# A change to a kernel

A Trainium2 kernel in raw Bass. Each change is traced through the code before it is run; then its result is given, and at the end why.

## The inputs

From the reference program:

~~~python
kernel_name = 'mk_vit_tower_d1_tok_img1024_r4_1ee65d'
~~~

The reference program's inputs, by name, type and shape:

~~~text
x: float32 [16, 3, 96, 96]
L0_tok_W: float32 [768, 256]
L0_tok_b: float32 [256]
L0_tok_cls_token: float32 [1, 1, 256]
L0_tok_pos_embedding: float32 [1, 37, 256]
L0_tok_gamma: float32 [256]
L0_tok_beta: float32 [256]
L0_attn_Wq: float32 [256, 256]
L0_attn_Wkv_short: float32 [256, 512]
L0_attn_Wkv_long: float32 [256, 512]
L0_attn_Wo: float32 [256, 256]
L0_attn_mix_weight: float32 []
L0_attn_decay_factor: float32 []
L0_ffn_expert_sel: float32 [32, 256]
L0_ffn_keys: float32 [32, 256, 128]
L0_ffn_values: float32 [32, 128, 256]
~~~

## The kernel

This version passes the check below. Parts that the changes do not touch are left out, as marked.

~~~python
from contextlib import ExitStack
import concourse.bass as bass
from concourse import mybir
F32 = mybir.dt.float32
F32R = mybir.dt.float32r
BF16 = mybir.dt.bfloat16
ALU = mybir.AluOpType
ACT = mybir.ActivationFunctionType
AX = mybir.AxisListType
P = 128
EPS = 1e-5
HEADS = 16
TOP = 4
Q, KS, VS, KL, VL, WO = range(6)
def vit_tower(nc, x, tok_w, tok_b, cls_token, pos, gamma, beta, wq, wkv_short, wkv_long, wo,
              mix_weight, decay_factor, expert_sel, keys, values, out):
    B, C, IMG, _ = x.shape
    PATCH = 16
    G = IMG // PATCH
    N = G * G + 1
    T = B * N
    D = tok_w.shape[1]
    DK = D // P
    KT = tok_w.shape[0] // P
    BH = B * G
    E, _, F = keys.shape
    HD = D // HEADS
    HH = P // HD
    HQ = HH * N
    HALF = T // 2
    BHALF = B // 2
    N2 = 2 * N
    TILES = [(t, min(P, T - t)) for t in range(0, T, P)]
    NT = len(TILES)
    LAST = TILES[-1][1]
    RING = 4
    AHEAD = 8
    assert HEADS == B and F == P and HQ == HALF and C * 2 == KT and T % 2 == 0 and HALF % 2 == 0
    with ExitStack() as ctx:
        def sb(name, shape, dt=F32, to=ctx):
            return to.enter_context(nc.sbuf_tensor(name, shape, dt))
        def sem(name):
            return ctx.enter_context(nc.semaphore(name))
# ... lines 44 to 94 left out
        o_part = sb("o_part", [P, DK, N])
        ot = sb("ot", [P, DK, T])
        o_split = [sb(f"o_{p}", [P, DK, T], F32R) for p in ("hi", "lo")]
        h2 = sb("h2", [P, NT, D])
        gate_e = sb("gate_e", [E, T])
# ... lines 100 to 105 left out
        gate_all = sb("gate_all", [P, RING, T])
        relu_h = sb("relu_h", [P, AHEAD, T])
        hg_f = sb("hg_f", [P, 2, T])
        hs = [sb(f"hs_{p}", [P, 2, T], F32R) for p in ("hi", "lo")]
        ps = ctx.enter_context(nc.psum_tensor("ps", [P, 8, 512], F32))
        v_dram = nc.dram_tensor("v_rows", [T, 2, D], F32, kind="Internal").ap()
        g_dram = nc.dram_tensor("gate_rows", [E, T], F32, kind="Internal").ap()
# ... lines 113 to 135 left out
        qk_done, qk_out_act, qk_out_dve = sem("qk_done"), sem("qk_out_act"), sem("qk_out_dve")
        v_done, v_out = sem("v_done"), [sem("v_out0"), sem("v_out1")]
        v_stored = [sem("v_stored0"), sem("v_stored1")]
        v_loaded = [sem("v_loaded0"), sem("v_loaded1")]
        k_copied, q_masked = sem("k_copied"), sem("q_masked")
        s_done, s_biased = sem("s_done"), sem("s_biased")
        bias_spread, bias_kept = sem("bias_spread"), sem("bias_kept")
        max_done, sub_done, exp_done, sum_done, inv_done = (
            sem(s) for s in ("max_done", "sub_done", "exp_done", "sum_done", "inv_done"))
        p_scaled, p_turned, p_copied, pv_done, half_out, o_out = (
            sem(s) for s in ("p_scaled", "p_turned", "p_copied", "pv_done", "half_out", "o_out"))
        s_cleared = sem("s_cleared")
        o_hi, o_lo, wo_done = sem("o_hi"), sem("o_lo"), sem("wo_done")
        h2_ready, x2_turned, x2_hi, x2_lo = sem("h2_ready"), sem("x2_turned"), sem("x2_hi"), sem("x2_lo")
        logit_done, gate_exp, gate_top, gate_back, gate_out, gate_stored = (
            sem(s) for s in ("logit_done", "gate_exp", "gate_top", "gate_back",
                             "gate_out", "gate_stored"))
        k_split, v_split = sem("k_split"), sem("v_split")
        ek_hi, ev_hi = sem("ek_hi"), sem("ev_hi")
        up_done, relu_done, gated, h_hi, h_lo, down_done = (
            sem(s) for s in ("up_done", "relu_done", "gated", "h_hi", "h_lo", "down_done"))
        tile_done, res_ready = sem("tile_done"), sem("res_ready")
        out_stored = sem("out_stored")
        def f32(ap):
            return ap.bitcast(F32)
        WG = G // 2
        def patch_view(t, k, g):
            v = t[:, k, :].rearrange("p (b n) -> p b n", n=N)[:, :, 1:N]
            return v.rearrange("p b (h w) -> p w b h", w=G)[:, WG * g:WG * g + WG]
        def patch_psum(bank):
            return ps[:, bank, 0:WG * BH].rearrange("p (w b h) -> p w b h", w=WG, b=B)
        pt_ps = ps[:, 4:6, :].rearrange("p a n -> p (a n)")[0:N2, 0:HEADS * N]
        def sorted_x(c):
            return x_cols[:, c].rearrange("p w (r q) -> p w r q", q=PATCH)
        def unsorted_x(c):
            return x_in[:, c, :].rearrange("p (r w q) -> p w r q", r=PATCH, w=G)
        def turned_ps(bank, n):
            return ps[:, bank, 0:DK * P].rearrange("p (k t) -> p k t", k=DK)[:, :, 0:n]
        def images_of(i):
            return min(B, -(-(TILES[i][0] + TILES[i][1]) // N))
        def qk_from_psum(eng, c, j):
            kind, h = j // DK, j % DK
            eng.wait_ge(qk_done, 3 * DK * c + j + 1)
            src = ps[:, 2 + j, 0:HALF]
            if kind == 0:
# ... lines 181 to 185 left out
            if c == 0:
                nc.scalar.activation(dst, src, ACT.Copy).then_inc(qk_out_act, 1)
            else:
                nc.vector.tensor_copy(dst, src).then_inc(qk_out_dve, 1)
        def low_of_weights(eng, m, done):
            eng.wait_ge(w_hi, m + 1)
            eng.tensor_tensor(w[1][:, :, W_ORDER[m], :], w_raw[:, :, W_ORDER[m], :], f32(w[0][:, :, W_ORDER[m], :]),
                              ALU.subtract).then_inc(done, 1)
        def values_from_psum(eng, i):
            n, bank = TILES[i][1], VALUES_BANK[i]
            eng.wait_ge(v_done, i + 1)
            if i >= 2:
                eng.wait_ge(v_stored[i % 2], 16 * (i // 2))
            for br in range(2):
                dst, src = v_sb[0:n, i % 2, br, :], ps[0:n, bank, br * D:(br + 1) * D]
                share = scal[0:n, 4 + br:5 + br]
                if eng is nc.vector:
                    last = nc.vector.tensor_scalar(dst, src, share, None, ALU.mult)
                else:
                    last = nc.scalar.activation(dst, src, ACT.Copy, scale=share)
            last.then_inc(v_out[i % 2], 1)
        def s_ps(slot):
            return ps[:, 2 + slot, 0:NT * N2]
        def spread_bias(i):
            return ps[:, 1, i * N:(i + 1) * N]
        def o_ps(slot):
            return ps[:, 6 + slot, 0:DK * N2]
        def down_ps(i):
            return ps[:, 4 + i // 2, (i % 2) * D:(i % 2) * D + D]
        FIRST_HALF_TILES = -(-HALF // P)
        WARM_UP = 8
        TURN_BEHIND = 3
        VALUES_BANK = (1, 6, 7, 6, 7)
        W_ORDER = (Q, KS, KL, VS, VL, WO)
        NORM_ORDER = ((0, 0), (0, 1), (1, 0), (0, 2), (1, 1), (2, 0), (1, 2), (2, 1), (0, 3), (3, 0), (2, 2), (0, 4), (3, 1),
                      (1, 3), (3, 2), (1, 4), (2, 3), (2, 4), (3, 3), (3, 4))
        MOMENTS_ORDER = tuple(m for m in NORM_ORDER if m[0] < 2)
        O_SPLIT_AT = {B - 2: (0,), B - 1: (1,), B: (2,), B + 3: (3,)}
        PROJECT_AT = {B: (0, 1), B + 1: (2,), B + 3: (3,)}
        NORM_AT = {B + 1: (0, 1), B + 2: (2,), B + 4: (3,)}
        X_TURN_AT = {B + 2: (0, 1), B + 3: (2,)}
        PROJECT_BANK = (0, 1, 0, 5, 4)
        block = ctx.enter_context(nc.Block())
        @block.sync
        def _(sp):
            for c in range(C):
                x_c = bass.AP(x.tensor, x.offset + c * IMG * IMG,
                              [[C * IMG * IMG, B], [PATCH * IMG, G], [1, PATCH * IMG]])
                sp.dma_start(x_in[:, c, :], x_c).then_inc(x_landed[c], 16)
            for n, (first, count, src) in enumerate(((Q, 1, wq), (KS, 2, wkv_short), (KL, 2, wkv_long), (WO, 1, wo))):
                sp.dma_start(w_raw[:, :, first:first + count, :].rearrange("p k a n -> p k (a n)"),
                             src.rearrange("(k p) n -> p k n", p=P)).then_inc(w_landed[n], 16)
            for vector, dst in ((gamma, gam), (beta, bet)):
# ... lines 239 to 242 left out
            def load_keys(e, slot):
                sp.dma_start(raw_k[:, slot, :].rearrange("p (k f) -> p k f", k=DK),
                             keys[bass.ds(e, 1)].rearrange("o (k p) f -> p (o k) f", p=P)).then_inc(k_landed[slot], 16)
            def load_values(e, slot):
                sp.dma_start(raw_v[:, slot, :],
                             values[bass.ds(e, 1)].rearrange("o p n -> p (o n)")).then_inc(v_landed[slot], 16)
# ... lines 249 to 256 left out
            def store_values(i):
                t0, n = TILES[i]
                sp.wait_ge(v_out[i % 2], i // 2 + 1)
                sp.dma_start(v_dram[t0:t0 + n], v_sb[0:n, i % 2]).then_inc(v_stored[i % 2], 16)
            def load_v(b, slot):
                for n in range(2):
                    sp.dma_start(v_now[n * N:(n + 1) * N, slot, :],
                                 v_dram[bass.ds(b * N, N), n, :]).then_inc(v_loaded[slot], 16)
# ... lines 265 to 277 left out
            def more_keys(e, u):
                sp.wait_ge(k_split, e - (RING - 1))
                load_keys(e, u)
            def more_values(e, u):
                sp.wait_ge(v_split, e - (RING - 1))
                load_values(e, u)
            more_keys(AHEAD, 0)
            more_keys(AHEAD + 1, 1)
            sp.wait_ge(gate_out, 1)
            sp.dma_start(g_dram, gate_t[:, :]).then_inc(gate_stored, 16)
            sp.wait_ge(gate_stored, 16)
            def load_gate(e, low, u):
                if low >= RING:
                    sp.wait_ge(gated, e - (RING - 1))
                row = g_dram[bass.ds(e, 1), :]
                sp.dma_start(gate_all[:, u, :], row.to_broadcast([P, T])).then_inc(g_landed[u], 16)
# ... lines 294 to 311 left out
        def _(act):
# ... lines 313 to 332 left out
            act.activation(sel_t[0][:, :, 0:E], ps[:, 2, 0:DK * E].rearrange("p (k e) -> p k e", k=DK), ACT.Copy).then_inc(sel_hi, 1)
            def high_keys(e, low, u):
                act.wait_ge(k_landed[u], 4 * e + (16 - 4 * u))
                if low >= RING:
                    act.wait_ge(up_done, e - (RING - 1))
                act.activation(ek[0][:, u], raw_k[:, u, :].rearrange("p (k f) -> p k f", k=DK), ACT.Copy).then_inc(ek_hi, 1)
            def high_values(e, low, u):
                act.wait_ge(v_landed[u], 4 * e + (16 - 4 * u))
                if low >= RING:
                    act.wait_ge(down_done, e - (RING - 1))
                act.activation(ev[0][:, u], raw_v[:, u], ACT.Copy).then_inc(ev_hi, 1)
            for e in range(RING):
                high_keys(e, e, e)
                high_values(e, e, e)
            def turned_high(i, bank, turned, done):
                t0, n = TILES[i]
                act.wait_ge(turned, i + 1)
                act.activation(xt[0][:, :, t0:t0 + n], turned_ps(bank, n), ACT.Copy).then_inc(done, 1)
            for i in range(NT):
                turned_high(i, i % 2, xn_turned, xt_hi)
# ... lines 353 to 363 left out
            def copy_keys(b, low, slot):
                if low >= 2:
                    act.wait_ge(s_done, b - 1)
                act.activation(k_now[:, slot], kt[:, :, bass.ds(b, 1)].rearrange("p k o n m -> p k (o n m)"),
                               ACT.Copy).then_inc(k_copied, 1)
            def exps(b, slot):
                act.wait_ge(sub_done, b + 1)
                act.activation(probs[:, slot, :], probs[:, slot, :], ACT.Exp).then_inc(exp_done, 1)
            def copy_probs(b, low, slot):
                act.wait_ge(p_turned, b + 1)
                if low >= 2:
                    act.wait_ge(pv_done, b - 1)
                act.activation(pt_sb[:, slot, :], pt_ps, ACT.Copy).then_inc(p_copied, 1)
            def own_half(b, low, u):
                act.wait_ge(pv_done, b + 1)
                if low >= 1:
                    act.wait_ge(o_out, b)
                act.activation(o_part[:, :, :], o_ps(u).rearrange("p (k t n) -> p k t n", k=DK, t=2)[:, :, 0, :],
                               ACT.Copy, scale=parity[:, 0:1]).then_inc(half_out, 1)
            def step(s, low, high, u):
                if high + 1 < B:
                    copy_keys(s + 1, low + 1, (u + 1) % 2)
                if low >= 5 and high <= B + 4:
                    own_half(s - 5, low - 5, (u + 1) % 2)
                if low >= 1 and high <= B:
                    exps(s - 1, (u + 1) % 2)
                if low >= 3 and high <= B + 2:
                    copy_probs(s - 3, low - 3, (u + 1) % 2)
            copy_keys(0, 0, 0)
            for s in range(8):
                step(s, s, s, s % 2)
                if s + 3 < NT:
                    values_from_psum(act, s + 3)
            with act.Fori(8, B - 3, 2) as s:
                for u in range(2):
                    step(s + u, 8, B - 3, u)
            def attended_high(i):
                t0, n = TILES[i]
                act.wait_ge(o_out, images_of(i))
                act.activation(o_split[0][:, :, t0:t0 + n], ot[:, :, t0:t0 + n], ACT.Copy).then_inc(o_hi, 1)
            for s in range(B - 2, B + 5):
                step(s, s, s, s % 2)
                for i in O_SPLIT_AT.get(s, ()):
                    attended_high(i)
                for i in X_TURN_AT.get(s, ()):
                    turned_high(i, 2 + i % 2, x2_turned, x2_hi)
            attended_high(NT - 1)
            for i in (NT - 2, NT - 1):
                turned_high(i, 2 + i % 2, x2_turned, x2_hi)
            act.wait_ge(logit_done, 1)
            act.activation(gate_t[:, :].rearrange("p (c t) -> p c t", c=2), ps[0:E, 6:8, 0:HALF], ACT.Copy).then_inc(logit_out, 1)
            act.wait_ge(logit_turned, 1)
            act.activation(gate_x[:, 0:NT - 1, :], ps[:, 4, 0:(NT - 1) * E].rearrange("p (i e) -> p i e", e=E), ACT.Exp, scale=-1.0)
            act.activation(gate_x[0:LAST, NT - 1, :], ps[0:LAST, 4, (NT - 1) * E:NT * E], ACT.Exp, scale=-1.0).then_inc(gate_exp, 1)
            def relu(e, low, u):
                act.wait_ge(up_done, e + 1)
                if low >= AHEAD:
                    act.wait_ge(gated, e - (AHEAD - 1))
                act.activation(relu_h[:, u, :].rearrange("p (c t) -> p c t", c=2),
                               ps[:, 2 * (u % 2):2 * (u % 2) + 2, 0:HALF], ACT.Relu).then_inc(relu_done, 1)
            def high_part(e, low, u):
                act.wait_ge(gated, e + 1)
                if low >= 2:
                    act.wait_ge(down_done, e - 1)
                act.activation(hs[0][:, u, :], hg_f[:, u, :], ACT.Copy).then_inc(h_hi, 1)
            for e in range(AHEAD):
                relu(e, e, e)
                if e >= 2:
                    high_keys(e + 2, e + 2, (e + 2) % RING)
                if e >= 6:
                    high_part(e - 6, e - 6, e % 2)
            with act.Fori(AHEAD, E - 2 * AHEAD + 1, AHEAD) as e:
                for u in range(AHEAD):
                    relu(e + u, AHEAD, u)
                    high_keys(e + (u + 2), RING, (u + 2) % RING)
                    high_part(e + (u - 6), 2, u % 2)
                    high_values(e + (u - RING), RING, u % RING)
            for e in range(E - AHEAD, E + 6):
                if e < E:
                    relu(e, e, e % AHEAD)
                if e + 2 < E:
                    high_keys(e + 2, e + 2, (e + 2) % RING)
                high_part(e - 6, e - 6, e % 2)
                if e - RING < E:
                    high_values(e - RING, e - RING, e % RING)
        @block.tensor
        def _(pe):
            def three(dst, stat, mov, first, last, **kw):
                pe.matmul(dst, stat[0], mov[0], start=first, stop=False, **kw)
                pe.matmul(dst, stat[0], mov[1], start=False, stop=False, **kw)
                return pe.matmul(dst, stat[1], mov[0], start=False, stop=last, **kw)
            pe.wait_ge(zeros_done, 1)
            for _ in range(WARM_UP):
                pe.matmul(ps[:, 7, :], zeros[:, 0:P], zeros[:, :], start=True, stop=True)
            pe.wait_ge(const_done, 2)
            def turn_patches(c):
                if c == 1:
                    pe.wait_ge(x_sorted2, 1)
                else:
                    pe.wait_ge(x_sorted, 1 + c // 2)
                for g in range(4 * c, 4 * c + 4):
# ... lines 465 to 471 left out
            def embed(i):
                t0, n = TILES[i]
                for k in range(KT):
                    mm = three(ps[0:n, 3 + i, 0:D], [a[:, k, t0:t0 + n] for a in pt], [a[:, k, :] for a in wt],
                               False, k == KT - 1)
                mm.then_inc(tok_done, 1)
            def turn_rows(i, bank, seen, slot, done):
                n = TILES[i][1]
                pe.wait_ge(xn_ready, seen)
                for k in range(DK):
                    mm = pe.transpose(ps[:, bank, k * P:k * P + n], xn[0:n, slot, k * P:(k + 1) * P], ident[0:n, 0:n])
                mm.then_inc(done, 1)
            def turn_first(i):
                if i == 1:
                    pe.wait_ge(bias_kept, 1)
                if i >= 2:
                    pe.wait_ge(xt_lo, i - 1)
                turn_rows(i, i % 2, i + 1, i % 2, xn_turned)
            turn_patches(0)
            pe.wait_ge(const_done, 3)
            pe.wait_ge(pos_ready, 1)
            for i, (t0, n) in enumerate(TILES):
                for p in range(2):
                    pe.matmul(ps[0:n, 3 + i, 0:D], pick[:].rearrange("p b n -> p (b n)")[:, t0:t0 + n],
# ... lines 496 to 505 left out
            pe.wait_ge(bias_ready, 1)
            for i, (t0, n) in enumerate(TILES):
                mm = pe.matmul(spread_bias(i)[0:n], f32(pick[:].rearrange("p b n -> p (b n)")[:, t0:t0 + n]), dist[:, 1, :],
                               start=True, stop=True)
# ... lines 510 to 514 left out
            def queries_keys(c, j):
                kind, h = (Q, KS, KL)[j // DK], j % DK
                for k in range(DK):
                    mm = three(ps[:, 2 + j, 0:HALF], [a[:, k, kind, h * P:(h + 1) * P] for a in w],
                               [a[:, k, c * HALF:(c + 1) * HALF] for a in xt], k == 0, k == DK - 1)
                mm.then_inc(qk_done, 1)
            def values_of(i):
                t0, n = TILES[i]
                for k in range(DK):
                    mm = three(ps[0:n, VALUES_BANK[i], :].rearrange("p (a n) -> p a n", a=2), [a[:, k, t0:t0 + n] for a in xt],
                               [a[:, k, VS:VL + 1:2, :] for a in w], k == 0, k == DK - 1)
                mm.then_inc(v_done, 1)
# ... lines 527 to 555 left out
            def scores(b, low, u):
                pe.wait_ge(q_masked, b + 1)
                pe.wait_ge(k_copied, b + 1)
                if low >= 2:
                    pe.wait_ge(sub_done, b - 1)
                for i, (t0, n) in enumerate(TILES):
                    halves = [k for k in range(DK) if t0 < (k + 1) * HQ and t0 + n > k * HQ]
                    for k in halves:
                        mm = pe.matmul(s_ps(u)[0:n, i * N2:(i + 1) * N2], q_now[:, u, t0 + k * P:t0 + k * P + n],
                                       k_now[:, u, k, :], start=k == halves[0], stop=k == halves[-1])
                mm.then_inc(s_done, 1)
            def turn_probs(b, low, u):
                pe.wait_ge(p_scaled, b + 1)
                if low >= 1:
                    pe.wait_ge(p_copied, b)
                for i, (t0, n) in enumerate(TILES):
                    mm = pe.transpose(pt_ps[:, t0:t0 + n], probs_n[0:n, u, i * N2:(i + 1) * N2], ident[0:n, 0:n])
                mm.then_inc(p_turned, 1)
            def weigh_values(b, low, u):
                pe.wait_ge(p_copied, b + 1)
                pe.wait_ge(v_loaded[u], 16 * b + (32 - 16 * u))
                if low >= 2:
                    pe.wait_ge(o_out, b - 1)
                for h in range(DK):
                    for j in range(HH // 2):
                        pair = h * (HH // 2) + j
                        mm = pe.matmul(o_ps(u)[32 * j:32 * j + 32, h * N2:(h + 1) * N2], v_now[:, u, 32 * pair:32 * pair + 32],
                                       pt_sb[:, u, pair * N2:(pair + 1) * N2], start=True, stop=True)
                mm.then_inc(pv_done, 1)
            def step(s, low, high, u):
                if high < B:
                    scores(s, low, u)
                if low >= 3 and high <= B + 2:
                    turn_probs(s - 3, low - 3, (u + 1) % 2)
                if low >= 4 and high <= B + 3:
                    weigh_values(s - 4, low - 4, u)
            for s in range(8):
                step(s, s, s, s % 2)
                if s + 3 < NT:
                    if s == 1:
                        pe.wait_ge(v_out[0], 2)
                    values_of(s + 3)
            with pe.Fori(8, B - 3, 2) as s:
                for u in range(2):
                    step(s + u, 8, B - 3, u)
            def project(i):
                t0, n = TILES[i]
                pe.wait_ge(o_lo, i + 1)
                if i >= 2:
                    pe.wait_ge(h2_ready, i - 1)
                for k in range(DK):
                    mm = three(ps[0:n, PROJECT_BANK[i], 0:D], [a[:, k, t0:t0 + n] for a in o_split],
                               [a[:, k, WO, :] for a in w], k == 0, k == DK - 1)
                mm.then_inc(wo_done, 1)
            def turn_second(i):
                if i == 0:
                    pe.wait_ge(sub_done, B)
                if i >= 2:
                    pe.wait_ge(x2_lo, i - 1)
                turn_rows(i, 2 + i % 2, NT + i + 1, (NT + i) % 2, x2_turned)
            pe.wait_ge(w_lo_pool, 3)
            for s in range(B - 2, B + 5):
                step(s, s, s, s % 2)
                for i in PROJECT_AT.get(s, ()):
                    project(i)
                for i in X_TURN_AT.get(s, ()):
                    turn_second(i)
            def logits(c):
                for k in range(DK):
                    mm = three(ps[:, 6 + c, 0:HALF], [a[:, k, :] for a in sel_t],
                               [a[:, k, c * HALF:(c + 1) * HALF] for a in xt], k == 0, k == DK - 1)
                return mm
            def up_half(u, c):
                for k in range(DK):
                    mm = three(ps[:, 2 * (u % 2) + c, 0:HALF], [a[:, u, k, :] for a in ek],
                               [a[:, k, c * HALF:(c + 1) * HALF] for a in xt], k == 0, k == DK - 1)
                return mm
            def expert_up(e, low, u):
                pe.wait_ge(k_split, e + 1)
                if low >= 2:
                    pe.wait_ge(relu_done, e - 1)
                up_half(u, 0)
                up_half(u, 1).then_inc(up_done, 1)
            pe.wait_ge(x2_lo, FIRST_HALF_TILES)
            pe.wait_ge(o_out, B - 1)
            logits(0)
            pe.wait_ge(k_split, 1)
            up_half(0, 0)
            project(NT - 1)
            turn_second(NT - 2)
            turn_second(NT - 1)
            pe.wait_ge(x2_lo, NT)
            pe.wait_ge(o_out, B)
            logits(1).then_inc(logit_done, 1)
            up_half(0, 1).then_inc(up_done, 1)
            def expert_down(e, u, last):
                pe.wait_ge(h_lo, e + 1)
                pe.wait_ge(v_split, e + 1)
                for i, (t0, n) in enumerate(TILES):
                    mm = three(down_ps(i)[0:n], [a[:, u % 2, t0:t0 + n] for a in hs], [a[:, u, :] for a in ev],
                               False, last, skip_group_check=True)
                    if last:
                        mm.then_inc(tile_done, 1)
                if not last:
                    mm.then_inc(down_done, 1)
            pe.wait_ge(logit_out, 1)
            for i, (t0, n) in enumerate(TILES):
                mm = pe.transpose(ps[0:n, 4, i * E:(i + 1) * E], gate_t[:, t0:t0 + n], ident[0:E, 0:E])
            mm.then_inc(logit_turned, 1)
            for e in range(1, 4):
                expert_up(e, e, e % RING)
            pe.wait_ge(gate_top, 1)
            for i, (t0, n) in enumerate(TILES):
                mm = pe.transpose(ps[:, 6:8, :].rearrange("p a n -> p (a n)")[0:E, t0:t0 + n], gates_top[0:n, i, :], ident[0:n, 0:n])
            mm.then_inc(gate_back, 1)
            for e in range(4, AHEAD):
                expert_up(e, e, e % RING)
            pe.wait_ge(gate_out, 1)
            for i in range((NT + 1) // 2):
                pe.matmul(ps[:, 4 + i, :], zeros[:, 0:P], zeros[:, :], start=True, stop=False, skip_group_check=True)
            with pe.Fori(AHEAD, E - RING + 1, RING) as e:
                for u in range(RING):
                    expert_up(e + u, AHEAD, u)
                    expert_down(e + (u - AHEAD), u, False)
            for e in range(E - AHEAD, E):
                expert_down(e, e % RING, e == E - 1)
        @block.vector
        def _(dve):
            count = [0]
            def chain(ins):
                count[0] += 1
                ins.then_inc(dve_step, 1)
                dve.wait_ge(dve_step, count[0])
# ... lines 689 to 702 left out
            chain(dve.tensor_copy(pos_split[0][:, :], pos_b[:, :]))
            dve.tensor_tensor(pos_split[1][:, :], pos_b[:, :], f32(pos_split[0][:, :]), ALU.subtract).then_inc(pos_ready, 1)
            for g in range(2 * KT):
                if g == KT - 2:
# ... lines 707 to 709 left out
                dve.tensor_tensor(patch_view(pt[1], g // 2, g % 2), patch_psum(g % 3),
                                  f32(patch_view(pt[0], g // 2, g % 2)), ALU.subtract).then_inc(patch_lo, 1)
                if g % 4 == 3:
                    c = g // 4
                    dve.wait_ge(wt_hi, c + 1)
                    dve.tensor_tensor(wt[1][:, 2 * c:2 * c + 2, :], wt_raw[:, 2 * c:2 * c + 2, :],
                                      f32(wt[0][:, 2 * c:2 * c + 2, :]), ALU.subtract).then_inc(wt_lo, 1)
            dve.wait_ge(const_done, 6)
            dve.wait_ge(scal_landed, 32)
# ... lines 719 to 731 left out
            def moments(which, i, src):
                if made[0]:
                    dve.wait_ge(var_ready, made[0])
                made[0] += 1
                chain(dve.bn_stats(stats[0:src.shape[0], :], src))
                dve.bn_aggr(mv[0:src.shape[0], which, i, :], stats[0:src.shape[0], :]).then_inc(var_ready, 1)
            def normed(which, i, n, rstd_seen, src, slot, turned, seen):
                dve.wait_ge(rstd_ready, rstd_seen)
                if seen >= 1:
                    dve.wait_ge(turned, seen)
                dve.tensor_scalar(xn[0:n, slot, :], src, mv[0:n, which, i, 0:1], rstd[0:n, which, i:i + 1],
                                  ALU.subtract, ALU.mult).then_inc(xn_ready, 1)
            def turned_low(i, bank, high, done):
                t0, n = TILES[i]
                dve.wait_ge(high, i + 1)
                dve.tensor_tensor(xt[1][:, :, t0:t0 + n], turned_ps(bank, n), f32(xt[0][:, :, t0:t0 + n]),
                                  ALU.subtract).then_inc(done, 1)
            def first_norm(i):
                n = TILES[i][1]
                dve.wait_ge(rstd_ready, MOMENTS_ORDER.index((0, i)) + 1)
                chain(dve.scalar_tensor_tensor(hg[0:n, :], ps[0:n, 3 + i, 0:D], mv[0:n, 0, i, 0:1], gam[0:n, :],
                                               ALU.subtract, ALU.mult))
                dve.scalar_tensor_tensor(h1[0:n, i, :], hg[0:n, :], rstd[0:n, 0, i:i + 1], bet[0:n, :],
                                         ALU.mult, ALU.add).then_inc(h1_ready, 1)
                dve.wait_ge(h1_ready, i + 1)
                moments(1, i, h1[0:n, i, :])
            def keep_selection_and_bias():
                dve.wait_ge(sel_hi, 1)
                dve.tensor_tensor(sel_t[1][:, :, 0:E], ps[:, 2, 0:DK * E].rearrange("p (k e) -> p k e", k=DK),
                                  f32(sel_t[0][:, :, 0:E]), ALU.subtract).then_inc(sel_lo, 1)
                dve.wait_ge(bias_spread, 1)
                dve.tensor_copy(bias_q[:, 0:NT - 1, :], ps[:, 1, 0:(NT - 1) * N].rearrange("p (i n) -> p i n", n=N))
                dve.tensor_copy(bias_q[0:LAST, NT - 1, :], spread_bias(NT - 1)[0:LAST]).then_inc(bias_kept, 1)
            dve.wait_ge(gb_landed, 32)
            for stage, i in NORM_ORDER:
# ... lines 767 to 774 left out
                elif stage == 2:
                    normed(1, i, n, MOMENTS_ORDER.index((1, i)) + 1, h1[0:n, i, :], i % 2, xn_turned, i - 1)
                else:
                    turned_low(i, i % 2, xt_hi, xt_lo)
            for j in range(DK, 3 * DK):
                qk_from_psum(dve, 1, j)
# ... lines 781 to 783 left out
            def add_bias(b, u):
                dve.wait_ge(s_done, b + 1)
                near = s_ps(u).rearrange("p (i r n) -> p i r n", i=NT, n=N)[:, :, 0, :]
                dve.tensor_tensor(near, near, bias_q[:, :, :], ALU.add).then_inc(s_biased, 1)
            def image_max(b, low, u):
                dve.wait_ge(s_biased, b + 1)
                if low >= 1:
                    dve.wait_ge(sub_done, b)
                dve.tensor_reduce(row_max[:, :], s_ps(u).rearrange("p (g n) -> p g n", n=N), AX.X, ALU.max).then_inc(max_done, 1)
            def less_max(b, low, u):
                dve.wait_ge(max_done, b + 1)
                if low >= 2:
                    dve.wait_ge(p_scaled, b - 1)
                dve.tensor_tensor(probs[:, u, :].rearrange("p (g n) -> p g n", n=N),
                                  s_ps(u).rearrange("p (g n) -> p g n", n=N),
                                  row_max[:, :].rearrange("p (g o) -> p g o", o=1).to_broadcast([P, 2 * NT, N]),
                                  ALU.subtract).then_inc(sub_done, 1)
            def sums(b, low, u):
                dve.wait_ge(exp_done, b + 1)
                if low >= 1:
                    dve.wait_ge(inv_done, b)
                dve.tensor_reduce(row_sum[:, :], probs[:, u, :].rearrange("p (g n) -> p g n", n=N), AX.X, ALU.add).then_inc(sum_done, 1)
            def inverse(b, low, u):
                dve.wait_ge(sum_done, b + 1)
                if low >= 2:
                    dve.wait_ge(p_scaled, b - 1)
                dve.reciprocal(row_inv[:, u, :], row_sum[:, :]).then_inc(inv_done, 1)
            def own_halves(b, u):
                dve.wait_ge(half_out, b + 1)
                dve.scalar_tensor_tensor(ot[:, :, bass.ds(b * N, N)],
                                         o_ps(u).rearrange("p (k t n) -> p k t n", k=DK, t=2)[:, :, 1, :],
                                         parity[:, 1:2], o_part[:, :, :], ALU.mult, ALU.add).then_inc(o_out, 1)
            def step(s, low, high, u):
                if high < B:
                    add_bias(s, u)
                    image_max(s, low, u)
                if low >= 1 and high <= B:
                    sums(s - 1, low - 1, (u + 1) % 2)
                if high < B:
                    less_max(s, low, u)
                if low >= 1 and high <= B:
                    inverse(s - 1, low - 1, (u + 1) % 2)
                if low >= 5 and high <= B + 4:
                    own_halves(s - 5, (u + 1) % 2)
            for s in range(8):
                step(s, s, s, s % 2)
            with dve.Fori(8, B - 3, 2) as s:
                for u in range(2):
                    step(s + u, 8, B - 3, u)
            def attended_low(i):
                t0, n = TILES[i]
                dve.wait_ge(o_hi, i + 1)
                dve.tensor_tensor(o_split[1][:, :, t0:t0 + n], ot[:, :, t0:t0 + n], f32(o_split[0][:, :, t0:t0 + n]),
                                  ALU.subtract).then_inc(o_lo, 1)
            def add_attended(i):
                n = TILES[i][1]
                dve.wait_ge(wo_done, i + 1)
                dve.tensor_tensor(h2[0:n, i, :], ps[0:n, PROJECT_BANK[i], 0:D], h1[0:n, i, :], ALU.add).then_inc(h2_ready, 1)
                dve.wait_ge(h2_ready, i + 1)
                moments(2, i, h2[0:n, i, :])
            def norm_second(i):
                turned, seen = (xn_turned, NT - 1 + i) if i < 1 else (x2_turned, i - 1)
                normed(2, i, TILES[i][1], 2 * NT + i + 1, h2[0:TILES[i][1], i, :], (NT + i) % 2, turned, seen)
            for s in range(B - 2, B + 5):
                step(s, s, s, s % 2)
                for i in O_SPLIT_AT.get(s, ()):
                    attended_low(i)
                for i in PROJECT_AT.get(s, ()):
                    add_attended(i)
                for i in NORM_AT.get(s, ()):
                    norm_second(i)
                for i in X_TURN_AT.get(s, ()):
                    turned_low(i, 2 + i % 2, x2_hi, x2_lo)
            attended_low(NT - 1)
            dve.memset(gates[:, :, 0:E], 0.0)
            chain(dve.memset(gates[:, :, E:E + TOP], -1.0))
            add_attended(NT - 1)
            turned_low(NT - 2, 2 + (NT - 2) % 2, x2_hi, x2_lo)
            norm_second(NT - 1)
            turned_low(NT - 1, 2 + (NT - 1) % 2, x2_hi, x2_lo)
            dve.wait_ge(gate_exp, 1)
            dve.tensor_scalar(gate_x[:, 0:NT - 1, :], gate_x[:, 0:NT - 1, :], 1.0, None, ALU.add)
            chain(dve.tensor_scalar(gate_x[0:LAST, NT - 1, :], gate_x[0:LAST, NT - 1, :], 1.0, None, ALU.add))
            dve.reciprocal(gates[:, 0:NT - 1, 0:E], gate_x[:, 0:NT - 1, :])
            chain(dve.reciprocal(gates[0:LAST, NT - 1, 0:E], gate_x[0:LAST, NT - 1, :]))
            for i in range(NT):
                last = dve.max(top8[:, i, :], gates[:, i, :])
            chain(last)
            chain(dve.memset(top8[:, :, TOP:8], -1.0))
            for i in range(NT):
                last = dve.match_replace(gates_rest[:, i, :], top8[:, i, :], gates[:, i, :], 0.0)
            chain(last)
            dve.tensor_tensor(gates_top[:, :, :], gates[:, :, 0:E], gates_rest[:, :, 0:E], ALU.subtract).then_inc(gate_top, 1)
            dve.wait_ge(gate_back, 1)
            dve.tensor_copy(gate_t[:, :], ps[:, 6:8, :].rearrange("p a n -> p (a n)")[0:E, 0:T]).then_inc(gate_out, 1)
            def apply_gate(e, low, u):
                dve.wait_ge(relu_done, e + 1)
                dve.wait_ge(g_landed[u % RING], 4 * e + (16 - 4 * (u % RING)))
                if low >= 2:
                    dve.wait_ge(h_lo, e - 1)
                dve.tensor_tensor(hg_f[:, u % 2, :], relu_h[:, u, :], gate_all[:, u % RING, :], ALU.mult).then_inc(gated, 1)
            def low_part(e, u):
                dve.wait_ge(h_hi, e + 1)
                dve.tensor_tensor(hs[1][:, u % 2, :], hg_f[:, u % 2, :], f32(hs[0][:, u % 2, :]), ALU.subtract).then_inc(h_lo, 1)
            apply_gate(0, 0, 0)
            apply_gate(1, 1, 1)
            low_part(0, 0)
            with dve.Fori(AHEAD, E - AHEAD + 1, AHEAD) as e:
                for u in range(AHEAD):
                    apply_gate(e + (u - 6), 2, (u + 2) % AHEAD)
                    low_part(e + (u - 7), (u + 1) % 2)
            for e in range(E, E + 7):
                if e - 6 < E:
                    apply_gate(e - 6, e - 6, (e - 6) % AHEAD)
                low_part(e - 7, (e - 7) % 2)
            for i in range(NT):
                n = TILES[i][1]
                dve.wait_ge(tile_done, min(NT, 2 * (i // 2) + 2))
                dve.tensor_tensor(h2[0:n, i, :], down_ps(i)[0:n], h2[0:n, i, :], ALU.add).then_inc(res_ready, 1)
        @block.gpsimd
        def _(pool):
            count = [0]
            def chain(ins):
                count[0] += 1
                ins.then_inc(pool_step, 1)
                pool.wait_ge(pool_step, count[0])
            chain(pool.memset(ident[:, :], 0.0))
            pool.affine_select(out=ident[:, :], in_=ident[:, :], compare_op=ALU.not_equal, fill=1.0, base=0,
                               pattern=[[-1, P]], channel_multiplier=1).then_inc(const_done, 2)
            chain(pool.memset(f32(pick[:, :, :]), 0.0))
            pool.affine_select(out=pick[:, :, :], in_=f32(pick[:, :, :]), compare_op=ALU.not_equal, fill=1.0, base=0,
                               pattern=[[0, B], [-1, N]], channel_multiplier=1).then_inc(const_done, 1)
            chain(pool.memset(head_mask[:, :], 1.0))
            chain(pool.affine_select(out=head_mask[:, :], in_=head_mask[:, :], compare_op=ALU.is_ge, fill=0.0, base=0,
                                     pattern=[[-HD, HH]], channel_multiplier=1))
            pool.affine_select(out=head_mask[:, :], in_=head_mask[:, :], compare_op=ALU.is_ge, fill=0.0, base=HD - 1,
                               pattern=[[HD, HH]], channel_multiplier=-1).then_inc(const_done, 1)
            pool.iota(dist_i[:, :], pattern=[[1, N]], base=0, channel_multiplier=-1).then_inc(const_done, 1)
            pool.memset(neg_half[:, :], -0.5).then_inc(const_done, 1)
            def inverse_std(which, i, n, seen):
                pool.wait_ge(var_ready, seen)
                chain(pool.tensor_scalar(veps[0:n, which, i:i + 1], mv[0:n, which, i, 1:2], EPS, None, ALU.add))
                pool.tensor_tensor(rstd[0:n, which, i:i + 1], veps[0:n, which, i:i + 1], neg_half[0:n, :],
                                   ALU.pow).then_inc(rstd_ready, 1)
            for m in range(1, len(W_ORDER), 2):
                low_of_weights(pool, m, w_lo_pool)
            for seen, (which, i) in enumerate(MOMENTS_ORDER):
                inverse_std(which, i, TILES[i][1], seen + 1)
            def rest_of_keys(e, u):
                pool.wait_ge(ek_hi, e + 1)
                pool.tensor_tensor(ek[1][:, u], raw_k[:, u, :].rearrange("p (k f) -> p k f", k=DK), f32(ek[0][:, u]),
                                   ALU.subtract).then_inc(k_split, 1)
            def rest_of_values(e, u):
                pool.wait_ge(ev_hi, e + 1)
                pool.tensor_tensor(ev[1][:, u], raw_v[:, u], f32(ev[0][:, u]), ALU.subtract).then_inc(v_split, 1)
            for e in range(RING):
                rest_of_keys(e, e)
                rest_of_values(e, e)
            pool.wait_ge(qk_out_act, 4 * DK)
            def mask_queries(b, low, u):
                if low >= 2:
                    pool.wait_ge(s_done, b - 1)
                q3 = qt[:, :, bass.ds(b * N, N)].rearrange("p k (o n) -> p k o n", o=1).to_broadcast([P, DK, HH, N])
                m3 = head_mask[:, :].rearrange("p (a h o) -> p a h o", a=1, o=1).to_broadcast([P, DK, HH, N])
                own = q_now[:, u].rearrange("p (k c) -> p k c", k=DK)[:, :, 0:HQ]
                pool.tensor_tensor(own.rearrange("p k (h n) -> p k h n", n=N), q3, m3, ALU.mult).then_inc(q_masked, 1)
            def scale_probs(b, low, u):
                pool.wait_ge(inv_done, b + 1)
                if low >= 2:
                    pool.wait_ge(p_turned, b - 1)
                pool.tensor_tensor(probs_n[:, u, :].rearrange("p (g n) -> p g n", n=N),
                                   probs[:, u, :].rearrange("p (g n) -> p g n", n=N),
                                   row_inv[:, u, :].rearrange("p (g o) -> p g o", o=1).to_broadcast([P, 2 * NT, N]),
                                   ALU.mult).then_inc(p_scaled, 1)
            def step(s, low, high, u):
                if low >= 2 and high <= B + 1:
                    scale_probs(s - 2, low - 2, u)
                if high + 2 < B:
                    mask_queries(s + 2, low + 2, u)
            pool.memset(q_now[:, :, HQ:HQ + P], 0.0)
            mask_queries(0, 0, 0)
            mask_queries(1, 1, 1)
            for s in range(8):
                step(s, s, s, s % 2)
            with pool.Fori(8, B - 3, 2) as s:
                for u in range(2):
                    step(s + u, 8, B - 3, u)
            for s in range(B - 2, B + 6):
                step(s, s, s, s % 2)
                for i in PROJECT_AT.get(s, ()):
                    inverse_std(2, i, TILES[i][1], 2 * NT + i + 1)
            inverse_std(2, NT - 1, LAST, 2 * NT + NT)
            for e in range(RING, AHEAD + 2):
                rest_of_keys(e, e % RING)
            with pool.Fori(AHEAD, E - 2 * RING + 1, RING) as e:
                for u in range(RING):
                    rest_of_keys(e + (u + 2), (u + 2) % RING)
                    rest_of_values(e + (u - RING), u)
            for e in range(E - RING, E + RING):
                if e + 2 < E:
                    rest_of_keys(e + 2, (e + 2) % RING)
                rest_of_values(e - RING, e % RING)
_INS = ['x', 'L0_tok_W', 'L0_tok_b', 'L0_tok_cls_token', 'L0_tok_pos_embedding', 'L0_tok_gamma', 'L0_tok_beta',
        'L0_attn_Wq', 'L0_attn_Wkv_short', 'L0_attn_Wkv_long', 'L0_attn_Wo', 'L0_attn_mix_weight',
        'L0_attn_decay_factor', 'L0_ffn_expert_sel', 'L0_ffn_keys', 'L0_ffn_values']
def kernel(**inputs):
    import numpy as _np
    import concourse.bacc as _bacc
    from concourse import mybir as _mybir
    from concourse.bass_utils import run_bass_kernel_spmd as _run
    nc = _bacc.Bacc("TRN2", target_bir_lowering=False, num_devices=1)
    arrays, args = {}, []
    for name in _INS:
        a = _np.ascontiguousarray(inputs[name])
        arrays[f"in_{name}_dram"] = a
        args.append(nc.dram_tensor(f"in_{name}_dram", a.shape, _mybir.dt.from_np(a.dtype), kind="ExternalInput").ap())
# ... lines 1000 to 1002 left out
    out = nc.dram_tensor("out_dram", (batch * rows, width), _mybir.dt.from_np(_np.dtype("float32")), kind="ExternalOutput").ap()
# ... lines 1004 to 1007 left out
~~~

## The check

Each version is built for the chip and then run in the instruction-level simulator with its race detector on. The run must end, and the outputs must be finite and agree with the reference within bounds. A version can fail by a data race, a semaphore race, a deadlock, NaN or inf, wrong values, a read of memory that it has not written, or a refusal by the build. The simulator fills memory that was never written with NaN and refuses most reads of bytes that still belong to an earlier tile. The race detector takes semaphore waits and drains, with what follows from them, as order. Queue order serves between TensorE's matmuls and transposes, except in the row-tile case below; on another engine it does not order a compute instruction's write after an earlier compute instruction's read, whatever the distance. It also counts as data races, when nothing orders them, two engines on one PSUM bank and 32-partition quadrant, reads included; two matmuls from different row tiles of one tiling mode into one bank and quadrant; and two Pool instructions in which different Q7 cores both read or both write the same 16 partitions, the cores being counted from each operand's start partition. A wait on an engine's compute instruction covers its earlier compute instructions. Most reads of SBUF or PSUM bytes last written under another tensor's name are refused, padding included.

## Change 1, to the kernel above

~~~diff
--- before.py
+++ after.py
@@ -204,6 +204,11 @@
                 else:
                     last = nc.scalar.activation(dst, src, ACT.Copy, scale=share)
             last.then_inc(v_out[i % 2], 1)
+        def attended_low(eng, i):
+            t0, n = TILES[i]
+            eng.wait_ge(o_hi, i + 1)
+            eng.tensor_tensor(o_split[1][:, :, t0:t0 + n], ot[:, :, t0:t0 + n], f32(o_split[0][:, :, t0:t0 + n]),
+                              ALU.subtract).then_inc(o_lo, 1)
         def s_ps(slot):
             return ps[:, 2 + slot, 0:NT * N2]
         def spread_bias(i):
@@ -220,10 +225,12 @@
         NORM_ORDER = ((0, 0), (0, 1), (1, 0), (0, 2), (1, 1), (2, 0), (1, 2), (2, 1), (0, 3), (3, 0), (2, 2), (0, 4), (3, 1),
                       (1, 3), (3, 2), (1, 4), (2, 3), (2, 4), (3, 3), (3, 4))
         MOMENTS_ORDER = tuple(m for m in NORM_ORDER if m[0] < 2)
-        O_SPLIT_AT = {B - 2: (0,), B - 1: (1,), B: (2,), B + 3: (3,)}
-        PROJECT_AT = {B: (0, 1), B + 1: (2,), B + 3: (3,)}
-        NORM_AT = {B + 1: (0, 1), B + 2: (2,), B + 4: (3,)}
-        X_TURN_AT = {B + 2: (0, 1), B + 3: (2,)}
+        O_HIGH_AT = {B - 2: 0, B - 1: 1, B: 2, B + 3: 3}
+        O_LOW_AT = {B - 2: 0, B - 1: 1, B: 2}
+        PROJECT_AT = {B - 1: 0, B: 1, B + 1: 2}
+        NORM_AT = {B: 0, B + 1: 1, B + 2: 2}
+        X_HIGH_AT = {B + 2: (0, 1)}
+        X_LOW_AT = {B + 3: (0, 1)}
         PROJECT_BANK = (0, 1, 0, 5, 4)
         block = ctx.enter_context(nc.Block())
         @block.sync
@@ -403,12 +410,12 @@
                 act.activation(o_split[0][:, :, t0:t0 + n], ot[:, :, t0:t0 + n], ACT.Copy).then_inc(o_hi, 1)
             for s in range(B - 2, B + 5):
                 step(s, s, s, s % 2)
-                for i in O_SPLIT_AT.get(s, ()):
-                    attended_high(i)
-                for i in X_TURN_AT.get(s, ()):
+                if s in O_HIGH_AT:
+                    attended_high(O_HIGH_AT[s])
+                for i in X_HIGH_AT.get(s, ()):
                     turned_high(i, 2 + i % 2, x2_turned, x2_hi)
             attended_high(NT - 1)
-            for i in (NT - 2, NT - 1):
+            for i in range(2, NT):
                 turned_high(i, 2 + i % 2, x2_turned, x2_hi)
             act.wait_ge(logit_done, 1)
             act.activation(gate_t[:, :].rearrange("p (c t) -> p c t", c=2), ps[0:E, 6:8, 0:HALF], ACT.Copy).then_inc(logit_out, 1)
@@ -428,21 +435,21 @@
                 act.activation(hs[0][:, u, :], hg_f[:, u, :], ACT.Copy).then_inc(h_hi, 1)
             for e in range(AHEAD):
                 relu(e, e, e)
-                if e >= 2:
-                    high_keys(e + 2, e + 2, (e + 2) % RING)
+                if e >= 1:
+                    high_keys(e + 3, e + 3, (e + 3) % RING)
                 if e >= 6:
                     high_part(e - 6, e - 6, e % 2)
             with act.Fori(AHEAD, E - 2 * AHEAD + 1, AHEAD) as e:
                 for u in range(AHEAD):
                     relu(e + u, AHEAD, u)
-                    high_keys(e + (u + 2), RING, (u + 2) % RING)
+                    high_keys(e + (u + 3), RING, (u + 3) % RING)
                     high_part(e + (u - 6), 2, u % 2)
                     high_values(e + (u - RING), RING, u % RING)
             for e in range(E - AHEAD, E + 6):
                 if e < E:
                     relu(e, e, e % AHEAD)
-                if e + 2 < E:
-                    high_keys(e + 2, e + 2, (e + 2) % RING)
+                if e + 3 < E:
+                    high_keys(e + 3, e + 3, (e + 3) % RING)
                 high_part(e - 6, e - 6, e % 2)
                 if e - RING < E:
                     high_values(e - RING, e - RING, e % RING)
@@ -616,10 +623,11 @@
             pe.wait_ge(w_lo_pool, 3)
             for s in range(B - 2, B + 5):
                 step(s, s, s, s % 2)
-                for i in PROJECT_AT.get(s, ()):
-                    project(i)
-                for i in X_TURN_AT.get(s, ()):
-                    turn_second(i)
+                if s in PROJECT_AT:
+                    project(PROJECT_AT[s])
+                if s == B + 2:
+                    turn_second(0)
+                    turn_second(1)
             def logits(c):
                 for k in range(DK):
                     mm = three(ps[:, 6 + c, 0:HALF], [a[:, k, :] for a in sel_t],
@@ -636,14 +644,16 @@
                     pe.wait_ge(relu_done, e - 1)
                 up_half(u, 0)
                 up_half(u, 1).then_inc(up_done, 1)
+            project(3)
+            turn_second(2)
+            project(4)
             pe.wait_ge(x2_lo, FIRST_HALF_TILES)
             pe.wait_ge(o_out, B - 1)
             logits(0)
             pe.wait_ge(k_split, 1)
             up_half(0, 0)
-            project(NT - 1)
-            turn_second(NT - 2)
-            turn_second(NT - 1)
+            turn_second(3)
+            turn_second(4)
             pe.wait_ge(x2_lo, NT)
             pe.wait_ge(o_out, B)
             logits(1).then_inc(logit_done, 1)
@@ -830,11 +840,6 @@
             with dve.Fori(8, B - 3, 2) as s:
                 for u in range(2):
                     step(s + u, 8, B - 3, u)
-            def attended_low(i):
-                t0, n = TILES[i]
-                dve.wait_ge(o_hi, i + 1)
-                dve.tensor_tensor(o_split[1][:, :, t0:t0 + n], ot[:, :, t0:t0 + n], f32(o_split[0][:, :, t0:t0 + n]),
-                                  ALU.subtract).then_inc(o_lo, 1)
             def add_attended(i):
                 n = TILES[i][1]
                 dve.wait_ge(wo_done, i + 1)
@@ -846,21 +851,22 @@
                 normed(2, i, TILES[i][1], 2 * NT + i + 1, h2[0:TILES[i][1], i, :], (NT + i) % 2, turned, seen)
             for s in range(B - 2, B + 5):
                 step(s, s, s, s % 2)
-                for i in O_SPLIT_AT.get(s, ()):
-                    attended_low(i)
-                for i in PROJECT_AT.get(s, ()):
-                    add_attended(i)
-                for i in NORM_AT.get(s, ()):
-                    norm_second(i)
-                for i in X_TURN_AT.get(s, ()):
+                if s in PROJECT_AT:
+                    add_attended(PROJECT_AT[s])
+                if s in NORM_AT:
+                    norm_second(NORM_AT[s])
+                for i in X_LOW_AT.get(s, ()):
                     turned_low(i, 2 + i % 2, x2_hi, x2_lo)
-            attended_low(NT - 1)
+            attended_low(dve, NT - 1)
             dve.memset(gates[:, :, 0:E], 0.0)
             chain(dve.memset(gates[:, :, E:E + TOP], -1.0))
-            add_attended(NT - 1)
-            turned_low(NT - 2, 2 + (NT - 2) % 2, x2_hi, x2_lo)
-            norm_second(NT - 1)
-            turned_low(NT - 1, 2 + (NT - 1) % 2, x2_hi, x2_lo)
+            add_attended(3)
+            turned_low(2, 2, x2_hi, x2_lo)
+            norm_second(3)
+            add_attended(4)
+            turned_low(3, 3, x2_hi, x2_lo)
+            norm_second(4)
+            turned_low(4, 2, x2_hi, x2_lo)
             dve.wait_ge(gate_exp, 1)
             dve.tensor_scalar(gate_x[:, 0:NT - 1, :], gate_x[:, 0:NT - 1, :], 1.0, None, ALU.add)
             chain(dve.tensor_scalar(gate_x[0:LAST, NT - 1, :], gate_x[0:LAST, NT - 1, :], 1.0, None, ALU.add))
@@ -968,20 +974,23 @@
             with pool.Fori(8, B - 3, 2) as s:
                 for u in range(2):
                     step(s + u, 8, B - 3, u)
-            for s in range(B - 2, B + 6):
+            for s in range(B - 2, B + 2):
                 step(s, s, s, s % 2)
-                for i in PROJECT_AT.get(s, ()):
-                    inverse_std(2, i, TILES[i][1], 2 * NT + i + 1)
-            inverse_std(2, NT - 1, LAST, 2 * NT + NT)
-            for e in range(RING, AHEAD + 2):
+                if s in O_LOW_AT:
+                    attended_low(pool, O_LOW_AT[s])
+            for i in range(NT):
+                if i == 3:
+                    attended_low(pool, 3)
+                inverse_std(2, i, TILES[i][1], 2 * NT + i + 1)
+            for e in range(RING, AHEAD + 3):
                 rest_of_keys(e, e % RING)
             with pool.Fori(AHEAD, E - 2 * RING + 1, RING) as e:
                 for u in range(RING):
-                    rest_of_keys(e + (u + 2), (u + 2) % RING)
+                    rest_of_keys(e + (u + 3), (u + 3) % RING)
                     rest_of_values(e + (u - RING), u)
             for e in range(E - RING, E + RING):
-                if e + 2 < E:
-                    rest_of_keys(e + 2, (e + 2) % RING)
+                if e + 3 < E:
+                    rest_of_keys(e + 3, (e + 3) % RING)
                 rest_of_values(e - RING, e % RING)
 _INS = ['x', 'L0_tok_W', 'L0_tok_b', 'L0_tok_cls_token', 'L0_tok_pos_embedding', 'L0_tok_gamma', 'L0_tok_beta',
         'L0_attn_Wq', 'L0_attn_Wkv_short', 'L0_attn_Wkv_long', 'L0_attn_Wo', 'L0_attn_mix_weight',
~~~

### Trace

1. The hunks, in order.
 - A shared `attended_low(eng, i)` moves up: it writes `o_split[1]`, reads `ot` and `o_split[0]`, waits on `o_hi`, increments `o_lo`.
 - The tables change: `O_HIGH_AT`, `O_LOW_AT`, `PROJECT_AT`, `NORM_AT`, `X_HIGH_AT`, `X_LOW_AT`.
 - Scalar: the tail uses the new tables, `range(2, NT)` for turns, and `high_keys` three ahead instead of two.
 - Tensor: `project(0..2)` in steps B-1, B, B+1; turns 0 and 1 at B+2; projects 3, 4 and turn 2 before `logits(0)`.
 - Vector: its `attended_low` is kept only for `NT - 1`; tail reordered.
 - Pool: attended_low 0 to 3, the `inverse_std` calls after the loop, `rest_of_keys` three ahead.

2. Sizes. `HEADS == B` gives B=16, and `HQ == HALF` gives HH*N = 8N, so HH=8, HD=16, D=256, DK=2. Five entries in `VALUES_BANK` and N=G*G+1 give N=37, T=592, HALF=296, NT=5, LAST=80. `images_of` gives 4, 7, 11, 14, 16. After Vector step s, `o_out` is s-4.

3. Operands on Pool. `attended_low(pool, i)` reads SBUF `ot` and `o_split[0]` and writes F32R SBUF `o_split[1]`; there is no PSUM operand, and `low_of_weights(pool, ...)` has the same form. `ot` is written by Vector's `own_halves`; Scalar's `act.wait_ge(o_out, images_of(i))` precedes `.then_inc(o_hi, 1)`, and Pool waits `o_hi` to i+1, so both inputs are ordered. All operands start at partition 0, so each Q7 core stays on its own 16 partitions.

4. Does the Pool tail drop a step? The loop now ends at s=17 instead of 21. `scale_probs` needs `high <= B + 1`, that is s ≤ 17, and `mask_queries` needs s+2 < 16. Nothing is lost.

5. Can the earlier projects deadlock? At s=14 Scalar issues `attended_high(0)` (`o_out` 4), and Pool `attended_low(0)`. At s=15 Tensor's `project(0)` needs `o_lo` 1; its own step 15 needs `p_scaled` 13, given by Pool at s=14 before that subtraction. Vector's `add_attended(0)` at s=15 then gets `wo_done` 1. At s=16 Vector's `norm_second(0)` waits `rstd_ready` 11, which Pool makes only after s=17's `scale_probs(15)`. That needs `inv_done` 16, and Vector's `inverse(15)` sits in step 16 ahead of `norm_second(0)`. It also needs `p_turned` 14, from Tensor's step 16, ahead of `project(1)`. Pool's `attended_low(2)` at s=16 needs `o_hi` 3, from Scalar step 16 (`o_out` 11, Vector step 15). No cycle here.

6. Step 18: `norm_second(2)` overwrites xn slot 1 after `x2_turned` 1, which `turn_second(0)` gives at s=18; that needs `xn_ready` 6, made at Vector step 16. `turn_second(1)` needs 7, made at step 17. Scalar's turned_high 0 and 1 at s=18 and Vector's turned_low at s=19 follow. This closes.

7. Now `o_lo` has two producers: Pool for i=0..3, Vector for i=4. Tensor waits `pe.wait_ge(o_lo, i + 1)`. For i=0, 1, 2 could Vector's increment stand in? `attended_low(dve, NT - 1)` follows Vector's step loop, which contains `add_attended(2)` with `wo_done` 3, so `project(2)` has already passed its wait on 3. Those three waits are safe.

8. For `project(3)` the wait is `o_lo >= 4`. Before it, Pool has given three. The fourth may be Pool's `attended_low(3)` or Vector's `attended_low(4)`. Does anything make Vector wait for Pool's? Vector's last Pool-dependent event before it is `norm_second(2)` at s=18, which waits `rstd_ready` 13. Pool's order is `inverse_std(2, 0..2)`, then `if i == 3: attended_low(pool, 3)`, so 13 is reached before that subtraction, not after. At s=19 and s=20 Vector runs `own_halves(14)`, `own_halves(15)` and turned_low 0, 1, whose waits are `half_out` and `x2_hi`, both from Scalar. Scalar's own waits there are `pv_done`, `o_out`, `x2_turned`; none depends on Pool's fourth `o_lo`. Then Vector waits `o_hi` 5, which Scalar gives by `attended_high(4)` after `o_out` 16, not after `o_lo`.

9. Does Tensor restore the order? Its `weigh_values(15)` and turns 0, 1 come before `project(3)` and use no `o_lo`. So with `o_hi` at 5, Pool may still be in tile 3 while Vector increments `o_lo` from 3 to 4. Then `project(3)` would pass and read columns 384..511 of `o_split[1]` before Pool wrote them. No wait names which increment is meant. The ambiguity does not depend on timing: no chain of waits orders the two increments, and a count of 4 can be met by either. The unordered read of `o_split[1]` follows from the same fault.

10. `project(4)` waits 5, which needs all five, so only the i=3 wait is ambiguous. The former version had all of them on Vector in one order.

11. The remaining tail. `project(3)` uses bank 5 and `project(4)` bank 4 after `weigh_values(15)`, which waited `p_copied` 16, so `pt_ps` is free. `turn_second(2)` writes bank 2 after `x2_lo` 1; `turn_second(3)` bank 3 after 2; `turn_second(4)` bank 2 after 3. Vector's order add 3, turned_low 2, norm 3, add 4, turned_low 3, norm 4, turned_low 4 matches Tensor's order, with `norm_second(4)` waiting `x2_turned` 3. No cycle.

12. Keys three ahead: Scalar does 4..10 in its first loop, then 11 at e=8, u=0; its wait there is `up_done` 8, while `relu(8)` has already waited 9. The last Fori trip e=E-16 ends at E-6 and the tail starts at E-5. Pool does 4..10, 11 onward, last trip ending at E-2, tail E-1. Counts agree. `high_keys(10)` now precedes `high_part(1)`; where the queue loads key 10 relative to the gate rows lies in left-out sync lines, so that point stays undecided.

13. Weighing. The `o_lo` wait on 4 in `project(3)` has two unordered candidates for its fourth increment, from Pool and from Vector, on every schedule. That comes before the expert stage, and the possible data race on `o_split[1]` is its consequence. The forecast is a semaphore race on `o_lo`, with a data race as the next most likely report.

Verdict before the run: it fails with a semaphore race (chance of passing: 5 in 100).

### Result

The version failed with a semaphore race.

~~~text
SemaphoreRace: DVE (I-2536) increments semaphore 187:o_lo from 4 to 5 and is not ordered after PE (I-1640)'s wait for it >= 4, which can be met by Pool (I-2940) (incremented it to 4) and also by this update: on hardware the wait may pass after either.
~~~

## Trying a fix

Step 8 already found this fault: PE (I-1640) is `project(3)` waiting for `o_lo` >= 4, Pool (I-2940) is `attended_low(pool, 3)`, and DVE (I-2536) is `attended_low(dve, NT - 1)`. The Vector increment must follow all four Pool increments; one wait on Vector supplies that.

~~~diff
--- before.py
+++ after.py
@@ -858,4 +858,5 @@
                 for i in X_LOW_AT.get(s, ()):
                     turned_low(i, 2 + i % 2, x2_hi, x2_lo)
+            dve.wait_ge(o_lo, NT - 1)
             attended_low(dve, NT - 1)
             dve.memset(gates[:, :, 0:E], 0.0)
~~~

Vector's fifth increment now follows the four that `project(3)` counts, so the wait on 4 has one meaning. Pool's fourth needs `var_ready` 13 and `o_hi` 4; Vector and Scalar give both before Vector's new wait, so no cycle arises. The remaining risk is the keys taken three ahead: `high_keys(10)` before `high_part(1)` may meet a load order in left-out sync lines and deadlock. Chance of passing: 80 in 100.

The patched version passed the check.

The pass confirms the added wait and ends the stated doubt about a deadlock at `high_keys(10)`, a guess at left-out sync lines, for the simulator; the patched version was not run on a chip. "must follow all four Pool increments" is too strong: following Tensor's wait would also be safe. The patch cures the fault and gives up the overlap of Vector's tile 4 with Pool's tile 3. No run tested the key hunks alone.

## Why change 1 failed

The message reports a breach of this rule: a wait for a count races with an update that could also meet it, unless that update is ordered after the wait or after the increments that the wait counted. In the first kernel Vector made all five `o_lo` increments in tile order, which protected these lines.

A chip could be harmed: the failing code lets Tensor pass on Vector's increment and read columns 384 to 511 of `o_split[1]` before Pool has written them, giving wrong values; not run.

The trace in hindsight. The forecast was right. Steps 7 to 9 decided it, and they hold.

The unordered read in step 9 is the consequence of the same ambiguity. The patched version lacks it: Vector increments `o_lo` only after its own wait for 4, so only Pool's increments can bring the count there.

Step 12 left one point open because sync lines are left out: key 10 loading against the gate rows. The patched version leaves the three-ahead keys unchanged and passes, so for the simulator that doubt is settled, along with the deadlock questions of steps 5, 6 and 11.

To carry over. When more than one engine raises a counting semaphore, as after a change that moves some of a helper's calls to another engine, check each wait value against every increment that it is not meant to count. Such an increment is safe when it is ordered after the wait or after the increments that the wait counts; if it could also meet the wait and is ordered after neither, the count does not identify the producer.
